# A change to a kernel

A Trainium2 kernel in raw Bass. Each change is traced through the code before it is run; then its result is given, and at the end why.

## The inputs

From the reference program:

~~~python
kernel_name = 'mk_xattn_ffn_d2_seqx_r4_22eaa5'
~~~

The reference program's inputs, by name, type and shape:

~~~text
x: float32 [4, 1024, 256]
ctx_1024: float32 [4, 77, 256]
mask_1x1xSxS2_fk1: float32 [1, 1, 1024, 77]
mask_Bx1xSxS2_bk1: bool [4, 1, 1024, 77]
L0_xattn_wq_w: float32 [256, 256]
L0_xattn_wq_b: float32 [256]
L0_xattn_wk_w: float32 [256, 256]
L0_xattn_wk_b: float32 [256]
L0_xattn_wv_w: float32 [256, 256]
L0_xattn_wv_b: float32 [256]
L0_xattn_wo_w: float32 [256, 256]
L0_xattn_wo_b: float32 [256]
L0_ffn_router: float32 [256, 8]
L0_ffn_experts_gate: float32 [8, 256, 128]
L0_ffn_experts_up: float32 [8, 256, 128]
L0_ffn_experts_down: float32 [8, 128, 256]
L0_ffn_shared_gate: float32 [256, 256]
L0_ffn_shared_up: float32 [256, 256]
L0_ffn_shared_down: float32 [256, 256]
L1_xattn_Wq: float32 [256, 256]
L1_xattn_bq: float32 [256]
L1_xattn_Wk: float32 [256, 256]
L1_xattn_bk: float32 [256]
L1_xattn_Wv: float32 [256, 256]
L1_xattn_bv: float32 [256]
L1_xattn_Wo: float32 [256, 256]
L1_xattn_bo: float32 [256]
L1_ffn_ln1_g: float32 [256]
L1_ffn_ln1_b: float32 [256]
L1_ffn_w1: float32 [1024, 256]
L1_ffn_b1: float32 [1024]
L1_ffn_ln2_g: float32 [1024]
L1_ffn_ln2_b: float32 [1024]
L1_ffn_w2: float32 [256, 1024]
L1_ffn_b2: float32 [256]
~~~

## The kernel

This version passes the check below. Parts that the changes do not touch are left out, as marked.

~~~python
from contextlib import ExitStack
import numpy as np
import concourse.bass as bass
from concourse import mybir
F32 = mybir.dt.float32
F32R = mybir.dt.float32r
BF16 = mybir.dt.bfloat16
U8 = mybir.dt.uint8
ALU = mybir.AluOpType
ACT = mybir.ActivationFunctionType
AX = mybir.AxisListType
P = 128
B, SQ, D = 4, 1024, 256
SK = 77
HEADS, DH = 16, 16
G = D // P
HG = HEADS // G
T = B * SQ // P
TB = SQ // P
CK = -(-HG * SK // P)
LASTK = HG * SK - (CK - 1) * P
QH = P // 4
PAIRS = HG // 2
ROWS_OF_HEADS = P // QH
HQ = HG // ROWS_OF_HEADS
NE, TOPK, DE, DS = 8, 2, 128, 256
CH = NE + DS // P
ST = 4
AHEAD = 2
ROWSETS, XSETS = 4, 3
NG = T // ST
GW = ST * P
ROW = D + 2 * NE
TURNS = 3
TOKENS = T * P
HALF = GW // 2
REGION = TOKENS + 2 * HALF
NH = TOPK * TOKENS // HALF + NE
NQ = NH // 2
WC = 2 * G * D + 2 * D
PIECE, RAW, SPLIT_FROM = 512, 4, 8
PIECES = CH + CH // 2
HID = 1024
KH = HID // P
QUAD = 4
# ... lines 46 to 51 stand in the diff
HUGE = 3e38
MAGIC = 1.5 * 2.0 ** 23
SCORE = DH ** -0.5
def piece(t, width):
    return bass.ds(t * width, width)
def hold(dve, sem, value, spare):
    dve.wait_ge(sem, value)
    dve.memset(spare, 0.0)
def count(eng, sem, n):
    if n > 0:
        eng.wait_ge(sem, n)
def lay_out_steps(step, lead, lag=0):
    for t in range(-lead, T + lag):
        step(t, t % 2, lambda k: 0 <= t + k < T)
def run_steps(eng, step, lead, lag=0):
    first, last = lag, T - lead
    some = lambda t: lambda k: 0 <= t + k < T
    for t in range(-lead, first):
        step(t, t % 2, some(t))
    pairs = (last - first) // 2
    with eng.Fori(0, pairs) as i:
        for u in range(2):
            step(2 * i + (first + u), (first + u) % 2, lambda k: True)
    for t in range(first + 2 * pairs, T + lag):
        step(t, t % 2, some(t))
def run_quads(step):
    lead, lag = 2, 1
    for q in range(-lead, NQ + lag):
        step(q, q // 2, q % 2, lambda k: 0 <= q + k < NQ)
def variance(dve, sb, tiles, v, s_v):
    dve.tensor_scalar(v, sb["mv"][:, tiles, 1], EPS, None, ALU.add).then_inc(s_v, 1)
def inverse_root(act, v, y, n, s_v, s_y):
    act.wait_ge(s_v, n + 1)
    act.activation(y, v, ACT.Ln).then_inc(s_y, 1)
    act.wait_ge(s_y, 2 * n + 1)
    act.activation(y, y, ACT.Exp, scale=-0.5).then_inc(s_y, 1)
def factors(dve, sb, tiles, v, y, n, s_y, s_f, to=("rs", "nm")):
    rs, nm = sb[to[0]][:, tiles], sb[to[1]][:, tiles]
    dve.wait_ge(s_y, 2 * n + 2)
    dve.tensor_tensor(rs, y, y, ALU.mult).then_inc(s_f, 1)
    dve.wait_ge(s_f, 5 * n + 1)
    dve.tensor_tensor(v, v, rs, ALU.mult).then_inc(s_f, 1)
    dve.wait_ge(s_f, 5 * n + 2)
    dve.tensor_scalar(v, v, -0.5, 1.5, ALU.mult, ALU.add).then_inc(s_f, 1)
    dve.wait_ge(s_f, 5 * n + 3)
    dve.tensor_tensor(rs, y, v, ALU.mult).then_inc(s_f, 1)
    dve.wait_ge(s_f, 5 * n + 4)
    dve.scalar_tensor_tensor(nm, sb["mv"][:, tiles, 0], -1.0, rs, ALU.mult, ALU.mult).then_inc(s_f, 1)
def open_norm(pool, sb, tiles, v, step, to):
    pool.tensor_scalar(v, sb["mv"][:, tiles, 1], EPS, None, ALU.add).then_inc(step, 1)
    pool.tensor_scalar(sb[to[1]][:, tiles], sb["mv"][:, tiles, 0], -1.0, None, ALU.mult).then_inc(step, 1)
def close_norm(pool, sb, tiles, v, powers, n, step, to):
    rs, nm = sb[to[0]][:, tiles], sb[to[1]][:, tiles]
    pool.wait_ge(step, 4 * n + 2)
    pool.tensor_tensor(rs, v, powers, ALU.pow).then_inc(step, 1)
    pool.wait_ge(step, 4 * n + 3)
    pool.tensor_tensor(nm, nm, rs, ALU.mult).then_inc(step, 1)
def keep_busy(pe, sb, bank, n):
    for _ in range(n):
        pe.matmul(bank[:, 0:P], sb["ident"][:], sb["ident"][:], start=True, stop=True, skip_group_check=True)
def norm_x(act, sb, t, done):
    act.activation(sb["ha"][:, t, :], sb["x"][:, t, :], ACT.Identity, scale=sb["rs_x"][:, t:t + 1],
                   bias=sb["nm_x"][:, t:t + 1]).then_inc(done, 1)
def offset_x(pool, sb, part):
    first, behind = OFFSETS[part:part + 2]
    own = sb["b2"][:].rearrange("p (a d) -> p a d", a=1).broadcast_to([P, behind - first, D])
    pool.dma_start(sb["x"][:, first:behind, :], own, accum_op=ALU.add).then_inc(sb["biased"][part], 16)
def scale_x(pool, sb, t, step):
    pool.tensor_tensor(sb["ha"][:, t, :], sb["ha"][:, t, :], sb["g1"][:], ALU.mult).then_inc(step, 1)
def shift_x(pool, sb, t, n, step):
    pool.wait_ge(step, n)
    pool.tensor_tensor(sb["ha"][:, t, :], sb["ha"][:, t, :], sb["c1"][:], ALU.add).then_inc(step, 1)
def largest_x(dve, sb, first, n, done):
    dve.tensor_reduce(sb["sa"][:, 0, first:first + n], sb["ha"][:, first:first + n, :], AX.X, ALU.max,
                      apply_absolute_value=True).then_inc(done, 1)
def unit_x(dve, sb, of, done):
    dve.tensor_scalar(sb["sa"][:, 1, of], sb["sa"][:, 0, of], sb["clip"][:, 0:1], 1.0 / 127.0, ALU.max,
                      ALU.mult).then_inc(done, 1)
def inverse_x(dve, sb, of, done):
    dve.reciprocal(sb["sa"][:, 2, of], sb["sa"][:, 1, of]).then_inc(done, 1)
def round_x(pool, sb, t, done):
    tile = sb["ha"][:, t, :]
    pool.tensor_scalar(tile, tile, sb["sa"][:, 2, t:t + 1], MAGIC, ALU.mult, ALU.add).then_inc(done, 1)
def diagonal(pool, sb, t, done):
    pool.tensor_scalar(sb["dg"][t % 2][:], sb["ident"][:], sb["sa"][:, 2, t:t + 1], 1.0, ALU.mult,
# ... lines 137 to 159 left out
def keys_phase(nc, dram, sb):
    with ExitStack() as ctx:
        sem = lambda n: taken(ctx, nc, sb, n + sb["tag"])
        sbt = lambda n, s, d=F32: ctx.enter_context(nc.sbuf_tensor(n + sb["tag"], s, d))
# ... lines 164 to 172 left out
        pst = lambda n, s: ctx.enter_context(nc.psum_tensor(n + sb["tag"], s, F32))
# ... lines 174 to 197 left out
        def _(pool):
# ... lines 199 to 201 left out
            pool.memset(sb["ident"][:], 0.0).then_inc(s_c, 1)
# ... lines 203 to 223 left out
            pool.affine_select(out=sb["ident"][:], in_=sb["ident"][:], compare_op=ALU.not_equal, fill=1.0,
# ... lines 225 to 237 left out
        def _(act):
# ... lines 239 to 246 left out
            for b in range(B):
# ... lines 248 to 250 left out
                act.activation(rep[b % 2][:, :, 0:HG * SK].rearrange("p g (a n) -> p g a n", n=SK),
                               c.broadcast_to([P, G, HG, SK]), ACT.Copy)
                act.activation(rep[b % 2][:, :, HG * SK:CK * P], sb["ctx"][:, :, 0:CK * P - HG * SK],
                               ACT.Copy).then_inc(s_rep, 1)
# ... lines 255 to 328 left out
def attention_phase(nc, dram, sb, layer):
    tag = sb["tag"]
    spent, sb["spent"] = sb["spent"] if layer else [], [] if layer else sb["spent"]
    with ExitStack() as ctx:
        sem = lambda n: taken(ctx, nc, sb, n + tag)
        sbt = lambda n, s, d=F32: ctx.enter_context(nc.sbuf_tensor(n + tag, s, d))
        pst = lambda n, s, d=F32: ctx.enter_context(nc.psum_tensor(n + tag, s, d))
# ... lines 336 to 367 left out
        if layer == 1:
# ... lines 369 to 373 left out
            halves = [slice(i * HID, (i + 1) * HID) for i in range(2)]
            yb = [sb["ha"][:, a * TB:(a + 1) * TB, :] for a in range(TOPK)]
            raw = [sb[n][:].rearrange("p k n -> p (k n)") for n in ("w1", "w2")]
            rounded = [sb[n][:].rearrange("p k n -> p (k n)") for n in ("q1", "q2")]
            ABS, TOTAL, ROWS = (4, 5, 6, 7), 8, (9, 11, 13, 15, 17, 19)
            SCALES, CLIPS, ROUNDS = (24, 25, 28, 29), (26, 27, 30, 31), (27, 28, 31, 32)
# ... lines 380 to 382 left out
        X, K, V, sel, MV = sb["x"], sb["K"], sb["V"], sb["sel"], sb["mv"]
# ... lines 384 to 438 left out
        def _(pool):
# ... lines 440 to 449 left out
            def bias(t):
                pool.wait_ge(normed, t + 1)
                pool.tensor_tensor(X[:, t, :], X[:, t, :], bo[:], ALU.add).then_inc(biased, 1)
# ... lines 453 to 456 left out
            def join(n, a):
# ... lines 458 to 462 left out
                pool.tensor_tensor(X[:, own, :], X[:, own, :], yb[a][:, 2 * n:2 * (n + 1), :], ALU.add).then_inc(joined, 1)
            def second_pair():
                own = X[:, AHEAD:ST, :]
# ... lines 466 to 468 left out
                for n in range(ST - AHEAD):
                    tile = X[:, AHEAD + n, :]
                    pool.tensor_tensor(tile, tile, sb["rep"][n][:, ST * D:(ST + 1) * D], ALU.add).then_inc(first_joined, 1)
            def second_half(a):
                of = X[:, ST:TB, :].rearrange("p t d -> p (t d)")
# ... lines 474 to 478 left out
            def rows_of(t):
                if t == ROWS[0]:
                    pool.wait_ge(sb["mlp_in"], 16 * len(MLP_ROWS))
                    pool.wait_ge(s_q, 2)
                    pool.tensor_scalar(sb["clip"][:], sb["wsi"][:], 1e-5, None, ALU.mult).then_inc(rows_ok, 1)
# ... lines 484 to 486 left out
                for n in range(4):
                    if t == ROWS[2 + n]:
                        row = sb[("g2", "c2")[n // 2]][:, n % 2 * 512:(n % 2 + 1) * 512]
# ... lines 490 to 534 left out
            def step(t, u, has):
# ... lines 536 to 540 left out
                if has(1):
                    bias(t + 1)
# ... lines 543 to 554 left out
        def _(pe):
            def turn_x(t, u):
                pe.wait_ge(normed, t + 1)
                count(pe, xt_sb, t)
                count(pe, pt_sb, J * (t - 3) + J - 2)
                for k in range(G):
                    mm = pe.transpose(spare_half(t)[:, k * P:(k + 1) * P], xn[u][:, k * P:(k + 1) * P], sb["ident"][:])
                mm.then_inc(xt_ps, 1)
            def queries(t, u):
                pe.wait_ge(xt_sb, t + 1)
                count(pe, masked, t)
# ... lines 566 to 571 left out
            def scores(t, u):
                pe.wait_ge(q_sb, t + 1)
                count(pe, masked, t)
# ... lines 575 to 580 left out
            def turn_p(t, u, j):
# ... lines 582 to 587 left out
                count(pe, pt_sb, J * t + j - 1)
                for n in of_chunks(j):
                    g, c = chunks[n]
                    mm = pe.transpose(pT[:, (J * t + j) % 2, (n % 4) * P:(n % 4 + 1) * P],
                                      pr[u][:, g, c * P:(c + 1) * P], sb["ident"][:])
                mm.then_inc(pt_ps, 1)
            def weigh(t, u):
                count(pe, o_norm, t)
# ... lines 596 to 608 left out
            def project(t, u):
                pe.wait_ge(o_norm, t + 1)
                count(pe, added, t)
# ... lines 612 to 615 left out
            def turn_first():
                pe.wait_ge(masked, T)
                for j in range(ST):
                    pe.wait_ge(first_normed, j + 1)
                    for k in range(G):
                        mm = pe.transpose(pS[:, j, k * P:(k + 1) * P], sb["sx"][0][:, j, k * P:(k + 1) * P], sb["ident"][:])
                    mm.then_inc(first_turned, 1)
            def head_turn():
                pe.wait_ge(masked, T)
                pe.wait_ge(x_round, 2)
                for n in range(2):
                    for k in range(G):
                        at = n * D + k * P
                        mm = pe.transpose(pS[:, 2, at:at + P], sb["ha"][:, n, k * P:(k + 1) * P], sb["ident"][:])
# ... lines 630 to 683 left out
        def _(act):
            if layer == 0:
                act.preload_act_table_set("natural_log_exp_and_others")
            def norm(t, u):
                count(act, factor_step, 4 * turned_by(t, own_norm))
                count(act, xt_ps, t - 1)
                act.activation(xn[u], X[:, t, :], ACT.Identity, scale=sb["rs"][:, t:t + 1],
                               bias=sb["nm"][:, t:t + 1]).then_inc(normed, 1)
            def xt_out(t, u):
                act.wait_ge(xt_ps, t + 1)
                count(act, q_ps, t - 1)
                act.activation(xt[u], spare_half(t), ACT.Copy).then_inc(xt_sb, 1)
            def q_out(t, u):
                act.wait_ge(q_ps, t + 1)
                count(act, scored, t - 1)
                for g in range(G):
                    last = act.activation(q[u][:, g * P:(g + 1) * P], asked(g), ACT.Identity,
                                          bias=bqkv[:, 0, g:g + 1])
                last.then_inc(q_sb, 1)
            def exp(t, u):
                act.wait_ge(shifted, t + 1)
                count(act, pt_ps, J * (t - 1))
                act.activation(pr[u][:, :, 0:NS].rearrange("p g (b n) -> p g b n", b=ROWS_OF_HEADS),
                               sm[u][:].rearrange("p (b g n) -> p g b n", b=ROWS_OF_HEADS, g=G), ACT.Exp).then_inc(exped, 1)
            def pt_out(t, u, j):
                if j == 0:
                    count(act, weighed, t - 1)
# ... lines 711 to 714 left out
                act.activation(pt[u][:, lo:lo + n, :].rearrange("p n t -> p (n t)"),
                               pT[:, (J * t + j) % 2, 0:n * P], ACT.Copy).then_inc(pt_sb, 1)
            def inverse(t, u):
# ... lines 718 to 720 left out
                act.activation(rc[u][:], rc[u][:], ACT.Exp, scale=-1.0).then_inc(recips, 1)
            def round_weights(n):
                act.wait_ge(sb["raw_in"][n % RAW], 16 * (n // RAW + 1))
                act.activation(weight_piece(sb, 0, n), raw_part(sb, n % RAW), ACT.Copy).then_inc(sb["split_high"], 1)
# ... lines 725 to 748 left out
            def norm_first(j):
                act.wait_ge(factor_step, 4 * turned_by(j, moe_norm))
                act.activation(sb["sx"][0][:, j, 0:D], X[:, j, :], ACT.Identity, scale=sb["rs"][:, j:j + 1],
                               bias=sb["nm"][:, j:j + 1]).then_inc(first_normed, 1)
            def high_first(j):
                act.wait_ge(first_turned, j + 1)
                act.activation(sb["xh_first"][opening(j)], turned_bank(j), ACT.Copy).then_inc(first_high, 1)
            def with_weights(t, u, has):
# ... lines 757 to 762 left out
                if layer == 1:
                    if t == T - 1:
                        act.wait_ge(head_turned, 1)
                        act.activation(sb["qat_first"][:].rearrange("p n k q -> p (n k q)"), pS[:, 2, :], ACT.Copy,
                                       bias=-MAGIC).then_inc(head_copied, 1)
                    if t in ABS:
                        n, half = ABS.index(t) // 2, halves[ABS.index(t) % 2]
                        act.wait_ge(sb["w_in"], 2 * 16)
                        act.activation(rounded[n][:, half], raw[n][:, half], ACT.Abs,
                                       accum_out=rowsum[:, ABS.index(t):ABS.index(t) + 1]).then_inc(s_abs, 1)
                    if t in ROUNDS:
                        n, half = ROUNDS.index(t) // 2, halves[ROUNDS.index(t) % 2]
                        act.wait_ge(s_clip, ROUNDS.index(t) + 1)
                        act.wait_ge(s_abs, len(ABS))
                        act.activation(rounded[n][:, half], raw[n][:, half], ACT.Copy, bias=-MAGIC).then_inc(w_rounded, 1)
# ... lines 778 to 781 left out
        def _(dve):
            def mask(t, u):
                dve.wait_ge(scored, t + 1)
                count(dve, exped, t - 1)
# ... lines 786 to 792 left out
            def largest(t, u):
                dve.wait_ge(masked, t + 1)
                dve.tensor_reduce(mx[u][:], sm[u][:].rearrange("p (h k) -> p h k", k=SK),
                                  AX.X, ALU.max).then_inc(maxed, 1)
# ... lines 797 to 802 left out
            def normalise(t, u):
                count(dve, projected, t - 1)
                dve.wait_ge(refined, 2 * t + 2)
                dve.scalar_tensor_tensor(ot[u][:], pO[:, 0:D], -1.0, rc[u][:], ALU.mult, ALU.mult).then_inc(o_norm, 1)
            def add(t):
                dve.wait_ge(projected, t + 1)
                dve.wait_ge(biased, t + 1)
                dve.tensor_tensor(X[:, t, :], pA[:, 0:D], X[:, t, :], ALU.add).then_inc(added, 1)
            def stats(t, u):
                dve.wait_ge(added, t + 1)
                dve.bn_stats(st[u][:], X[:, t, :]).then_inc(stated, 1)
# ... lines 814 to 821 left out
            def early_stats(t):
# ... lines 823 to 831 left out
                for n in ahead(t):
                    dve.bn_stats(early[:, n, :], X[:, n, :]).then_inc(early_st, 1)
# ... lines 834 to 837 left out
            def scales():
                dve.wait_ge(s_tot, 1)
                dve.tensor_reduce(wabs[:], pO[:, 0:4].rearrange("p (n h) -> p n h", h=2), AX.X, ALU.add).then_inc(s_q, 1)
                dve.wait_ge(s_q, 1)
                dve.tensor_scalar(sb["wsi"][:], wabs[:], 1.0 / (HID * D), 1e-5, ALU.mult, ALU.max).then_inc(s_q, 1)
                dve.wait_ge(s_q, 2)
                dve.reciprocal(wsc[:], sb["wsi"][:]).then_inc(s_q, 1)
            def quantise(t):
                if t in SCALES:
                    n, half = SCALES.index(t) // 2, halves[SCALES.index(t) % 2]
                    dve.wait_ge(s_q, 3)
                    dve.tensor_scalar(raw[n][:, half], raw[n][:, half], wsc[:, n:n + 1], 1.0, ALU.mult,
                                      ALU.min).then_inc(s_scaled, 1)
                if t in CLIPS:
                    n, half = CLIPS.index(t) // 2, halves[CLIPS.index(t) % 2]
                    dve.wait_ge(s_scaled, CLIPS.index(t) + 1)
                    dve.tensor_scalar(raw[n][:, half], raw[n][:, half], -1.0, MAGIC, ALU.max, ALU.add).then_inc(s_clip, 1)
# ... lines 855 to 915 left out
def moe_phase(nc, dram, sb):
    tag = sb["tag"]
    spent, sb["spent"] = sb["spent"], []
    with ExitStack() as ctx:
        sem = lambda n: taken(ctx, nc, sb, n + tag)
        sbt = lambda n, s, d=F32: ctx.enter_context(nc.sbuf_tensor(n + tag, s, d))
        pst = lambda n, s, d=F32: ctx.enter_context(nc.psum_tensor(n + tag, s, d))
# ... lines 923 to 990 left out
        X = sb["x"][:].rearrange("p t d -> p (t d)")
        f32 = lambda ap: ap.bitcast(F32)
        RS, NM = sb["rs"], sb["nm"]
# ... lines 994 to 1004 left out
        def _(sp):
# ... lines 1006 to 1021 left out
            for q in range(NQ):
# ... lines 1023 to 1025 left out
                for half in range(2):
                    n, to = 2 * q + half, sx[q % 2][:, half * (ST // 2):(half + 1) * (ST // 2), :]
# ... lines 1028 to 1063 left out
        def _(pe):
# ... lines 1065 to 1068 left out
            def turn(g, j):
# ... lines 1070 to 1072 left out
                for k in range(G):
                    mm = pe.transpose(pX[:, k * P:(k + 1) * P], rows[g % ROWSETS][:, j, k * P:(k + 1) * P], sb["ident"][:])
# ... lines 1075 to 1082 left out
            def route_back(g):
                pe.wait_ge(l_sb, g + 1)
                for j in range(ST):
                    mm = pe.transpose(pL[:, j * P:(j + 1) * P], lg[:, j * P:(j + 1) * P], sb["ident"][:])
# ... lines 1087 to 1113 left out
            def down(s, c):
                n = 2 * s + c
                pe.wait_ge(hl_ok, n + 3)
                if c == 0:
                    pe.wait_ge(added, s + 1)
                wh, wl = W[:, NE + c, 2 * G * D:2 * G * D + D], W[:, NE + c, 2 * G * D + D:WC]
                for j in range(ST):
                    h, l = hh[c][:, j * P:(j + 1) * P], hl[c][:, j * P:(j + 1) * P]
                    pe.matmul(pD[:, j, :], h, wh, start=(c == 0 and j % 2 == 0), stop=False, skip_group_check=True)
                    pe.matmul(pD[:, j, :], h, wl, start=False, stop=False, skip_group_check=True)
                    mm = pe.matmul(pD[:, j, :], l, wh, start=False, stop=(c == 1), skip_group_check=True)
                mm.then_inc(dn_ps, 1)
# ... lines 1126 to 1128 left out
            def group(s):
# ... lines 1130 to 1140 left out
                down(s, 0)
                turn_ahead(s, 3)
                down(s, 1)
# ... lines 1144 to 1163 left out
            down(0, 0)
            turn(2, 3)
            down(0, 1)
# ... lines 1167 to 1174 left out
            def quad_turn(q, h, u):
                pe.wait_ge(loaded[u], 32 * (h + 1))
                pe.wait_ge(q_low, 2 * q + 1)
                for k in range(G):
                    for j in range(ST):
                        mm = pe.transpose(bX[k][:, j * P:(j + 1) * P], sx[u][:, j, k * P:(k + 1) * P], sb["ident"][:])
                    mm.then_inc(q_turned, 1)
            def quad_gate_up(q, u):
# ... lines 1183 to 1185 left out
                for half in range(2):
                    own = slice(half * HALF, (half + 1) * HALF)
                    for a in range(2):
                        for k in range(G):
                            at = k * D + a * P
                            mm = three(pe, pGU[u][:, a, own], wb[u][:, half, at:at + P],
                                       wb[u][:, half, G * D + at:G * D + at + P],
# ... lines 1193 to 1244 left out
        def _(act):
# ... lines 1246 to 1249 left out
            def norm(g, j):
# ... lines 1251 to 1254 left out
                act.activation(rows[g % ROWSETS][:, j, 0:D], X[:, piece(t, D)], ACT.Identity, scale=RS[:, bass.ds(t, 1)],
                               bias=NM[:, bass.ds(t, 1)]).then_inc(normed, 1)
            def x_high(g, j):
                u = g % XSETS
                act.wait_ge(xt_ps, ST * g + j + 1)
                act.activation(xh[u][:, :, j * P:(j + 1) * P], pX[:, 0:D].rearrange("p (k n) -> p k n", k=G),
                               ACT.Copy).then_inc(xh_ok, 1)
            def logits_out(g):
                act.wait_ge(l_ps, g + 1)
                act.activation(lg[:], pL[:], ACT.Copy).then_inc(l_sb, 1)
            def replicate(b):
                c = sb["ctx"][:, :, b * SK:(b + 1) * SK].rearrange("p g (a n) -> p g a n", a=1)
                act.activation(copies[b].rearrange("p g (a n) -> p g a n", n=SK), c.broadcast_to([P, G, TURNS, SK]),
                               ACT.Copy).then_inc(s_rep, 1)
            def soft(g):
                act.wait_ge(dist, g + 1)
                act.activation(ex[:], ds_[:], ACT.Silu)
                act.activation(en[:], ds_[:], ACT.Silu, scale=-1.0).then_inc(exped, 1)
# ... lines 1273 to 1275 left out
            def high(s, c):
# ... lines 1277 to 1279 left out
                act.activation(hh[c][:], hf[c][:], ACT.Copy).then_inc(hh_ok, 1)
# ... lines 1281 to 1331 left out
            def quad_high(q, u, k):
                act.wait_ge(q_turned, 2 * q + k + 1)
                act.activation(xh[u][:, k, :], bX[k][:], ACT.Copy).then_inc(q_high, 1)
            def gate_up_weights(q, u):
                act.wait_ge(q_gated, q + 1)
                for half in range(2):
                    n = 2 * q + half
                    at = act.value_load(tab_w[0:1, n:n + 1], min_val=0, max_val=(NE - 1) * WC)
                    last = act.activation(wb[u][:, half, :], flat_w[:, bass.ds(at, 2 * G * D)], ACT.Copy)
# ... lines 1341 to 1344 left out
            def quad_hh(q, u):
                act.wait_ge(q_mixed, q + 3)
                act.wait_ge(q_down, q + 1)
                act.activation(hh[u][:], hf[u][:], ACT.Copy).then_inc(q_hh, 1)
# ... lines 1349 to 1373 left out
        def _(dve):
# ... lines 1375 to 1400 left out
            def compare(g):
# ... lines 1402 to 1405 left out
                dve.tensor_reduce(top[:], lt[:], AX.X, ALU.max).then_inc(r_chain, 1)
# ... lines 1407 to 1410 left out
            def rank_of(g):
# ... lines 1412 to 1420 left out
                dve.tensor_reduce(rank[:], gt[:], AX.X, ALU.add).then_inc(r_chain, 1)
            def choose(g):
# ... lines 1423 to 1426 left out
                dve.tensor_reduce(selb[1 - u][:, ST, :], selb[u][:].rearrange("p s e -> p e s"), AX.X,
# ... lines 1428 to 1431 left out
            def describe(g):
                r = R * g
                dve.wait_ge(exped, g + 1)
                dve.reciprocal(en[:], en[:]).then_inc(r_chain, 1)
# ... lines 1436 to 1439 left out
            def shares(g):
                r = R * g
                dve.wait_ge(r_chain, r + 11)
                dve.tensor_reduce(sums[:, 0, :], ex[:], AX.X, ALU.add).then_inc(r_chain, 1)
                dve.wait_ge(r_chain, r + 13)
                dve.reciprocal(sums[:, 1, :], sums[:, 0, :]).then_inc(r_chain, 1)
# ... lines 1446 to 1451 left out
            def addresses(g):
# ... lines 1453 to 1459 left out
                dve.tensor_reduce(place[:], chosen[:].rearrange("p a j e -> p (a j) e"), AX.X, ALU.add).then_inc(r_chain, 1)
# ... lines 1461 to 1472 left out
            def add(s):
                dve.wait_ge(dn_ps, 2 * s + 4)
                xs = X[:, bass.ds(s * (ST * D), ST * D)]
# ... lines 1476 to 1539 left out
            table([
                lambda: dve.tensor_scalar(room[:], totals, HALF / 2 - 0.5, 1.0 / HALF, ALU.add, ALU.mult),
                lambda: dve.tensor_scalar(room[:], room[:], MAGIC, None, ALU.add),
                lambda: dve.tensor_scalar(room[:], room[:], -MAGIC, None, ALU.add),
# ... lines 1544 to 1546 left out
                lambda: dve.tensor_reduce(owner[:], later[:], AX.X, ALU.add),
# ... lines 1548 to 1552 left out
                lambda: dve.tensor_reduce(offset[:], later[:], AX.X, ALU.add),
# ... lines 1554 to 1569 left out
            def meta(q, h, u):
                dve.wait_ge(loaded[u], 32 * (h + 1))
                for half in range(2):
                    n, j = 2 * q + half, slice(half * (ST // 2), (half + 1) * (ST // 2))
# ... lines 1574 to 1578 left out
                dve.tensor_reduce(of.rearrange("p (j m) -> p j m", m=2), mt[u][:], AX.X, ALU.add).then_inc(m_step, 1)
                dve.wait_ge(m_step, 4 * q + 3)
                to = of.rearrange("p (j m) -> p j m", m=2)[:, :, 1]
                dve.scalar_tensor_tensor(aside[u][:], to, 0.0, spill[:, u, :], ALU.is_equal, ALU.mult).then_inc(m_step, 1)
                dve.wait_ge(m_step, 4 * q + 4)
                dve.tensor_tensor(qidx[:, bass.ds(q * ST, ST)], to, aside[u][:], ALU.add).then_inc(q_meta, 1)
            def quad_product(q, u):
                dve.wait_ge(q_silued, q + 1)
                dve.wait_ge(q_hl, q + 1)
                dve.tensor_tensor(hf[u][:], pGU[u][:, 1, :], sg[u][:], ALU.mult).then_inc(q_mixed, 1)
            def quad_hl(q, u):
                dve.wait_ge(q_hh, q + 1)
                dve.wait_ge(q_down, q + 1)
                dve.tensor_tensor(hl[u][:], hf[u][:], f32(hh[u][:]), ALU.subtract).then_inc(q_hl, 1)
            def quad_out(q, u):
                dve.wait_ge(q_down, q + 3)
                dve.wait_ge(ys_free, q + 1)
                own = cfd[:, bass.ds(q * (ST * 2), ST * 2)].rearrange("p (j m) -> p j m", m=2)[:, :, 0:1]
                dve.tensor_tensor(ys[u][:], pD[:], own.broadcast_to([P, ST, D]), ALU.mult).then_inc(q_out, 1)
            def step(q, h, u, has):
                if has(-1):
                    quad_out(q - 1, 1 - u)
                if has(0):
                    quad_hl(q, u)
                if has(2):
                    quad_low(q + 2, u, 0)
                    quad_low(q + 2, u, 1)
                    meta(q + 2, h + 1, u)
                if has(1):
                    quad_product(q + 1, 1 - u)
            run_quads(step)
            dve.wait_ge(s_bo, 1)
            dve.tensor_tensor(bo[:], bo[:], pX[:, 0:D], ALU.add).then_inc(s_bo, 1)
            for g in range(G):
                dve.wait_ge(s_kt, g + 1)
                dve.tensor_scalar(kt[g], bK[:, g, 0:B * SK], bqkv[:, 1, g:g + 1], SCORE,
                                  ALU.add, ALU.mult).then_inc(s_kc, 1)
            def keys_of(g):
                dve.wait_ge(s_kc, g + 1)
                spread = sb["K1"][:, :, g, :].rearrange("p b (h k) -> p b h k", k=SK)
                of = kt[g].rearrange("p (b a k) -> p b a k", a=1, k=SK).broadcast_to([P, B, HQ, SK])
                own = sb["hmask"][:].rearrange("p (b h a) -> p b h a", b=1, a=1).broadcast_to([P, B, HQ, SK])
                dve.tensor_tensor(spread, of, own, ALU.mult)
            def values(b):
                dve.wait_ge(s_v, b + 1)
                own = sb["sel"][:].rearrange("p c (g w) -> p c g w", g=1).broadcast_to([P, CK, G, P // 2])
                dve.tensor_tensor(sb["V1"][:, b, :, :, :].rearrange("p g c w -> p c g w"),
                                  bV[b % 2][:, 0:CK * P].rearrange("p (c g w) -> p c g w", g=G, w=P // 2),
                                  own, ALU.mult).then_inc(s_vb, 1)
            keys_of(0)
            values(0)
            values(1)
            keys_of(1)
            values(2)
            values(3)
            dve.wait_ge(sb["y_in"][0], 16 * TOPK)
            for a in range(TOPK):
                if a > 0:
                    dve.wait_ge(joined, a)
                dve.tensor_tensor(sb["x"][:, first, :], sb["x"][:, first, :], sx[a][:, first, 0:D], ALU.add).then_inc(joined, 1)
            dve.wait_ge(joined, TOPK)
            for t in range(AHEAD):
                last = dve.bn_stats(st[:, t, :], sb["x"][:, t, :])
            last.then_inc(s_bn, 1)
            dve.wait_ge(s_bn, 1)
            for t in range(AHEAD):
                last = dve.bn_aggr(sb["mv"][:, t, :], st[:, t, :])
            last.then_inc(s_bn, 1)
            dve.wait_ge(s_bn, 2)
            variance(dve, sb, first, vf[:], s_var)
            factors(dve, sb, first, vf[:], yf[:], 0, s_y, s_f)
def mlp_phase(nc, dram, sb):
    with ExitStack() as ctx:
        sem = lambda n: ctx.enter_context(nc.semaphore(n + "_m"))
        sbt = lambda n, s, d=F32: ctx.enter_context(nc.sbuf_tensor(n + "_m", s, d))
        pst = lambda n, s, d=F32: ctx.enter_context(nc.psum_tensor(n + "_m", s, d))
        (factor_step, x_normed, x_step, x_max, x_unit, x_inverse, diag_ok, qx_ok, qat_ps, qat_sb,
         up_ps, gelu_ok, mean_ok, squared, var_ok, rooted, centred, affine, hmax_ok, hs1_ok, hs_ok, qh_ok, qct_ps, qct_sb,
         down_ps, y_ok, half_ok) = (sem(n) for n in (
             "factor_step", "x_normed", "x_step", "x_max", "x_unit", "x_inverse", "diag_ok",
             "qx_ok", "qat_ps", "qat_sb", "up_ps", "gelu_ok", "mean_ok", "squared", "var_ok", "rooted", "centred", "affine",
             "hmax_ok", "hs1_ok", "hs_ok", "qh_ok", "qct_ps", "qct_sb", "down_ps", "y_ok", "half_ok"))
        stored = sb["stored"]
# ... lines 1662 to 1674 stand in the diff
        pA = pst("pA", [P, 2, D])
        pY = pst("pY", [P, 512])
        block = ctx.enter_context(nc.Block())
        out = dram["out"].rearrange("b s d -> (b s) d")
# ... lines 1679 to 1686 stand in the diff
            for t in range(T):
                sp.wait_ge(y_ok, t + 1)
                sp.dma_start(out[t * P:(t + 1) * P, :], tile(t)).then_inc(stored, 16)
            sp.wait_ge(stored, 16 * T)
# ... lines 1691 to 1697 stand in the diff
                pool.wait_ge(x_inverse, t // QUAD)
                round_x(pool, sb, t, qx_ok)
            def turned_scale(t):
                pool.wait_ge(x_inverse, t // QUAD)
                pool.wait_ge(up_ps, t - 1)
                diagonal(pool, sb, t, diag_ok)
            def mean(t, u):
                pool.wait_ge(gelu_ok, t + 1)
                pool.tensor_scalar(col(se[u], 1), col(se[u], 0), -1.0 / HID, None, ALU.mult).then_inc(mean_ok, 1)
            def root(t, u):
                pool.wait_ge(squared, t + 1)
# ... lines 1709 to 1714 stand in the diff
                if has(2):
                    pool.wait_ge(affine, t + 3)
                if has(3):
# ... lines 1718 to 1723 stand in the diff
                if 0 <= n < len(own):
                    if (t + 5) % 2 == 0:
                        pool.wait_ge(x_normed, n + 1)
                        scale_x(pool, sb, XT + n, x_step)
                    else:
                        shift_x(pool, sb, XT + n, t + 5, x_step)
                if t == len(own) + 3:
                    pool.wait_ge(x_normed, len(own))
                    offset_x(pool, sb, len(OFFSETS) - 2)
            run(step)
        @block.tensor
        def _(pe):
            pe.wait_ge(sb["first_up"], 1)
            pe.sem_inc(qat_ps, 1)
            pe.sem_inc(up_ps, 1)
            def turn_x(p):
                count(pe, qx_ok, 2 * p + 2 - QUAD)
                count(pe, qat_sb, p)
                for n in range(2):
                    for k in range(G):
                        mm = pe.transpose(pA[:, n, k * P:(k + 1) * P], ha[:, 2 * p + n, k * P:(k + 1) * P], sb["ident"][:])
                mm.then_inc(qat_ps, 1)
            def offset(t, u):
                count(pe, diag_ok, t + 1 - READY)
                count(pe, gelu_ok, t - 1)
                for n in range(2):
                    half_row = slice(n * 512, (n + 1) * 512)
                    pe.matmul(pU[u][:, half_row], dg[u][:], sb["b1"][:, half_row], start=True, stop=False)
            def up(t, u):
                pe.wait_ge(qat_sb, t // 2 + 1)
                for n in range(2):
                    half_row = slice(n * 512, (n + 1) * 512)
                    for k in range(G):
                        mm = pe.matmul(pU[u][:, half_row], qat[t // 2 % 2][:, t % 2, k, :], sb["q1"][:, k, half_row],
                                       start=False, stop=(k == G - 1))
                mm.then_inc(up_ps, 1)
            def turn_h(t, u):
# ... lines 1761 to 1773 stand in the diff
                    turn_h(t + 1, 1 - u)
                if has(4) and t > -4:
                    up(t + 4, u)
                if t == -1:
                    down(0, 0)
                if has(5) and t > -5:
                    if (t + 5) % 2 == 0:
                        turn_x((t + 5) // 2)
                    offset(t + 5, 1 - u)
                if has(1) and t > -1:
                    down(t + 1, 1 - u)
            run(step)
        @block.scalar
        def _(act):
            act.sem_inc(qat_sb, 1)
            def x_turned(p):
                act.wait_ge(qat_ps, p + 1)
                count(act, up_ps, 2 * (p - 1))
                act.activation(qat[p % 2][:].rearrange("p n k q -> p (n k q)"), pA[:].rearrange("p n d -> p (n d)"),
# ... lines 1793 to 1799 stand in the diff
                act.activation(sq[:], ge[u][:], ACT.Square, bias=col(se[u], 0), scale=-float(HID),
                               accum_out=col(se[u], 2)).then_inc(squared, 1)
            def h_turned(t, u):
                act.wait_ge(qct_ps, t + 1)
                count(act, down_ps, t - 1)
                act.activation(qct[u][:].rearrange("p k n -> p (k n)"), pC[:], ACT.Copy, bias=-MAGIC).then_inc(qct_sb, 1)
            def gelu(t, u):
                act.wait_ge(up_ps, t + 1)
                count(act, squared, t - 1)
                count(act, centred, t - 1)
                count(act, mean_ok, t - 1)
                act.activation(ge[u][:], pU[u][:], ACT.Gelu, scale=sa[:, 1, t:t + 1],
                               accum_out=col(se[u], 0)).then_inc(gelu_ok, 1)
            def step(t, u, has):
                if has(3):
                    squares(t + 3, 1 - u)
                if has(1):
                    h_turned(t + 1, 1 - u)
                if has(4):
                    gelu(t + 4, u)
                if has(5) and t > -5 and (t + 5) % 2 == 0:
                    x_turned((t + 5) // 2)
                n = (t + 6) // 2
                if t % 2 == 0 and n < len(own):
                    if XT + n == last.start:
                        act.wait_ge(factor_step, 4)
                    norm_x(act, sb, XT + n, x_normed)
                if has(2):
                    h_rounded(t + 2, u)
            run(step)
        @block.vector
# ... lines 1831 to 1859 stand in the diff
                    return
                if phase < 2:
                    first = q * QUAD + 2 * phase
                    count(dve, x_step, 2 * (first + 2 - XT))
                    largest_x(dve, sb, first, 2, x_max)
                elif phase == 2:
                    dve.wait_ge(x_max, 2 * q)
                    unit_x(dve, sb, slice(q * QUAD, (q + 1) * QUAD), x_unit)
                else:
# ... lines 1869 to 1885 stand in the diff
        dram["slots"] = nc.dram_tensor("slots", (NE * REGION, ROW), F32).ap()
        dram["mixed"] = nc.dram_tensor("mixed", (1 + TOPK * TOKENS + 2 * GW, D), F32).ap()
        def keep(name, shape, dt=F32):
            sb[name] = ctx.enter_context(nc.sbuf_tensor(name, shape, dt))
        keep("x", [P, T, D])
        keep("mv", [P, T, 2])
        keep("rs", [P, T])
        keep("nm", [P, T])
        keep("ident", [P, P])
        keep("ones", [P, P])
        keep("hm8", [P, HG])
        keep("hmask", [P, HQ])
        keep("kmask", [P, CK, HG])
        keep("sel", [P, CK, P // 2])
        keep("lower", [P, NE, NE])
        keep("tri", [P, P])
        keep("tok_i", [P, T], mybir.dt.int32)
        keep("nth_i", [P, NH], mybir.dt.int32)
        keep("spill_i", [P, 2, ST], mybir.dt.int32)
        keep("ctx", [P, G, B * SK])
        keep("m1", [P, T, SK], U8)
        keep("wsi", [P, 2])
        for name in ("m0_in", "moe_in", "mlp_in", "w_in", "split_high", "split_low", "stored", "first_up"):
            sb[name] = ctx.enter_context(nc.semaphore(name))
        sb["x_in"] = [ctx.enter_context(nc.semaphore(f"x_in{b}")) for b in range(B)]
        sb["raw_in"] = [ctx.enter_context(nc.semaphore(f"raw_in{n}")) for n in range(RAW)]
        sb["moved"] = [[ctx.enter_context(nc.semaphore(f"moved{u}_{j}")) for j in range(ST)] for u in range(ROWSETS)]
        sb["out_moved"] = [ctx.enter_context(nc.semaphore(f"out_moved{n}")) for n in range(2)]
        sb["got"] = [[ctx.enter_context(nc.semaphore(f"got{a}_{b}")) for b in range(B)] for a in range(TOPK)]
        sb["att_in"] = [ctx.enter_context(nc.semaphore(f"att_in{n}")) for n in range(2)]
        sb["biased"] = [ctx.enter_context(nc.semaphore(f"biased{n}")) for n in range(len(OFFSETS) - 1)]
        for name in ("aw", "bqkv", "bo"):
            sb[name] = [None, None]
        def attention_weights(stack, layer):
            for name, shape in (("aw", [P, G, 4 * D]), ("bqkv", [P, 3, G]), ("bo", [P, D])):
                sb[name][layer] = stack.enter_context(nc.sbuf_tensor(f"{name}{layer}", shape, F32))
        def attention(layer):
            with ExitStack() as att:
                sb["tag"] = f"_a{layer}"
                own = lambda n, shape: att.enter_context(nc.sbuf_tensor(n, shape, F32))
                if layer == 0:
                    sb["K"], sb["V"] = own("K0", [P, B, G, HQ * SK]), own("V0", [P, B, G, CK, P // 2])
                    sb["mask"] = own("mask0", [P, TB, SK])
                    keys_phase(nc, dram, sb)
                else:
                    sb["K"], sb["V"] = sb["K1"], sb["V1"]
                    sb["mask"] = own("mask1", [P, T, SK])
                    sb["w1"], sb["w2"] = own("w1", [P, G, HID]), own("w2", [P, KH, D])
                attention_phase(nc, dram, sb, layer)
        keep("K1", [P, B, G, HQ * SK])
        keep("V1", [P, B, G, CK, P // 2])
        sb["rep"] = [ctx.enter_context(nc.sbuf_tensor(f"rep{i}", [P, G * CK * P], F32)) for i in range(2)]
        sb["sx"] = [ctx.enter_context(nc.sbuf_tensor(f"sx{i}", [P, ST, ROW], F32)) for i in range(2)]
        sb["y_in"] = [ctx.enter_context(nc.semaphore(f"first_in{n}")) for n in range(3)]
        attention_weights(ctx, 1)
        moe = ExitStack()
        sb["rt"] = moe.enter_context(nc.sbuf_tensor("rt", [P, G, NE], F32))
        sb["W"] = moe.enter_context(nc.sbuf_tensor("W", [P, CH, WC], F32R))
        for name, shape in (("wrh", [P, G, P]), ("wrl", [P, G, P]), ("xh_first", [P, G, GW]), ("xl_first", [P, G, GW])):
            sb[name] = moe.enter_context(nc.sbuf_tensor(name, shape, F32R))
        with ExitStack() as first:
            attention_weights(first, 0)
            attention(0)
        sb["tag"] = "_f0"
        moe_phase(nc, dram, sb)
        moe.close()
        for name, w in zip(MLP_ROWS, (D, D, HID, HID, HID, D)):
            keep(name, [P, w])
        keep("ha", [P, T, D])
        keep("sa", [P, 3, T])
        keep("clip", [P, 2])
        keep("rs_x", [P, T])
        keep("nm_x", [P, T])
        sb["dg"] = [ctx.enter_context(nc.sbuf_tensor(f"dg{n}", [P, P], F32)) for n in range(2)]
        keep("qat_first", [P, 2, G, P], BF16)
        keep("q1", [P, G, HID], BF16)
        keep("q2", [P, KH, D], BF16)
        sb["pS"] = ctx.enter_context(nc.psum_tensor("pS", [P, 4, 512], F32))
        attention(1)
        mlp_phase(nc, dram, sb)
def kernel(**inputs):
# ... lines 1967 to 1969 left out
    keep = {
# ... lines 1971 to 1987 left out
        "b1": a["L1_ffn_b1"].reshape(1, HID), "g2": a["L1_ffn_ln2_g"].reshape(1, HID),
        "c2": a["L1_ffn_ln2_b"].reshape(1, HID), "b2": a["L1_ffn_b2"].reshape(1, D),
# ... lines 1990 to 2000 left out
~~~

## The check

Each version is built for the chip and then run in the instruction-level simulator with its race detector on. The run must end, and the outputs must be finite and agree with the reference within bounds. A version can fail by a data race, a semaphore race, a deadlock, NaN or inf, wrong values, a read of memory that it has not written, or a refusal by the build. The simulator fills memory that was never written with NaN and refuses most reads of bytes that still belong to an earlier tile. The race detector takes semaphore waits and drains, with what follows from them, as order. Queue order serves between TensorE's matmuls and transposes, except in the row-tile case below; on another engine it does not order a compute instruction's write after an earlier compute instruction's read, whatever the distance. It also counts as data races, when nothing orders them, two engines on one PSUM bank and 32-partition quadrant, reads included; two matmuls from different row tiles of one tiling mode into one bank and quadrant; and two Pool instructions in which different Q7 cores both read or both write the same 16 partitions, the cores being counted from each operand's start partition. A wait on an engine's compute instruction covers its earlier compute instructions. Most reads of SBUF or PSUM bytes last written under another tensor's name are refused, padding included.

## Change 1, to the kernel above

~~~diff
--- before.py
+++ after.py
@@ -46,6 +46,7 @@
 READY = 2
 XT = T - 10
 OFFSETS = (0, TB, 2 * TB, XT, T)
+HSETS, SSETS = 3, 4
 MLP_ROWS = ("g1", "c1", "b1", "g2", "c2", "b2")
 EPS = 1e-5
 NEG = -1e9
@@ -1662,13 +1663,14 @@
         ha, sa, dg = sb["ha"], sb["sa"], sb["dg"]
         last = slice(T - ST, T)
         vr, powers = sbt("var", [P, ST]), sbt("powers", [P, ST])
+        minus = sbt("minus", [P, 1])
         own = range(XT, T)
         qat = [sb["qat_first"], sbt("qat_second", [P, 2, G, P], BF16)]
         ge = [sbt(f"ge{i}", [P, HID]) for i in range(2)]
-        hn = [sbt(f"hn{i}", [P, HID]) for i in range(2)]
+        hn = [sbt(f"hn{i}", [P, HID]) for i in range(HSETS)]
         sq = sbt("sq", [P, HID])
         se = [sbt(f"se{i}", [P, 8]) for i in range(2)]
-        sc = [sbt(f"sc{i}", [P, 8]) for i in range(2)]
+        sc = [sbt(f"sc{i}", [P, 8]) for i in range(SSETS)]
         qct = [sbt(f"qct{i}", [P, KH, P], BF16) for i in range(2)]
         pU = [sb["pS"][:, 2 * i:2 * i + 2, :].rearrange("p b n -> p (b n)") for i in range(2)]
         pC = pst("pC", [P, HID])
@@ -1679,8 +1681,9 @@
         LEAD = 6
         tile = lambda t: sb["x"][:, t, :]
         col = lambda s, n: s[:, n:n + 1]
-        def run(step):
-            for t in range(-LEAD, T):
+        half = lambda t: pY[:, t % 2 * D:(t % 2 + 1) * D]
+        def run(step, lag=0):
+            for t in range(-LEAD, T + lag):
                 step(t, t % 2, lambda k: 0 <= t + k < T)
         @block.sync
         def _(sp):
@@ -1691,7 +1694,8 @@
         @block.gpsimd
         def _(pool):
             pool.memset(powers[:], -0.5).then_inc(half_ok, 1)
-            pool.wait_ge(half_ok, 1)
+            pool.memset(minus[:], -1.0).then_inc(half_ok, 1)
+            pool.wait_ge(half_ok, 2)
             open_norm(pool, sb, last, vr[:], factor_step, ("rs_x", "nm_x"))
             close_norm(pool, sb, last, vr[:], powers[:], 0, factor_step, ("rs_x", "nm_x"))
             def rounded(t):
@@ -1709,6 +1713,15 @@
                 pool.tensor_scalar(col(se[u], 3), col(se[u], 2), 1.0 / HID ** 3, EPS, ALU.mult, ALU.add).then_inc(var_ok, 1)
                 pool.wait_ge(var_ok, t + 1)
                 pool.tensor_tensor(col(se[u], 4), col(se[u], 3), powers[:, 0:1], ALU.pow).then_inc(rooted, 1)
+            def unit_h(t):
+                own = sc[t % SSETS]
+                pool.wait_ge(hmax_ok, t + 1)
+                pool.tensor_scalar(col(own, 1), col(own, 0), sb["clip"][:, 1:2], 1.0 / 127.0, ALU.max,
+                                   ALU.mult).then_inc(hs1_ok, 1)
+            def inverse_h(t):
+                own = sc[t % SSETS]
+                pool.wait_ge(hs1_ok, t + 1)
+                pool.tensor_tensor(col(own, 2), col(own, 1), minus[:], ALU.pow).then_inc(hs_ok, 1)
             def step(t, u, has):
                 if has(3):
                     mean(t + 3, 1 - u)
@@ -1718,6 +1731,9 @@
                     root(t + 3, 1 - u)
                 if has(7) and t + 7 >= QUAD:
                     rounded(t + 7)
+                if has(2):
+                    unit_h(t + 2)
+                    inverse_h(t + 2)
                 if has(6) and t + 6 >= READY:
                     turned_scale(t + 6)
                 n = (t + 5) // 2
@@ -1761,13 +1777,13 @@
                 pe.wait_ge(qh_ok, t + 1)
                 count(pe, qct_sb, t)
                 for k in range(KH):
-                    mm = pe.transpose(pC[:, k * P:(k + 1) * P], hn[u][:, k * P:(k + 1) * P], sb["ident"][:])
+                    mm = pe.transpose(pC[:, k * P:(k + 1) * P], hn[t % HSETS][:, k * P:(k + 1) * P], sb["ident"][:])
                 mm.then_inc(qct_ps, 1)
             def down(t, u):
                 pe.wait_ge(qct_sb, t + 1)
-                count(pe, y_ok, t)
+                count(pe, y_ok, t - 1)
                 for k in range(KH):
-                    mm = pe.matmul(pY[:, 0:D], qct[u][:, k, :], sb["q2"][:, k, :], start=(k == 0), stop=(k == KH - 1))
+                    mm = pe.matmul(half(t), qct[u][:, k, :], sb["q2"][:, k, :], start=(k == 0), stop=(k == KH - 1))
                 mm.then_inc(down_ps, 1)
             def step(t, u, has):
                 if has(1):
@@ -1793,7 +1809,8 @@
                                ACT.Copy, bias=-MAGIC).then_inc(qat_sb, 1)
             def h_rounded(t, u):
                 act.wait_ge(hs_ok, t + 1)
-                act.activation(hn[u][:], hn[u][:], ACT.Copy, bias=MAGIC, scale=col(sc[u], 2)).then_inc(qh_ok, 1)
+                own = hn[t % HSETS][:]
+                act.activation(own, own, ACT.Copy, bias=MAGIC, scale=col(sc[t % SSETS], 2)).then_inc(qh_ok, 1)
             def squares(t, u):
                 act.wait_ge(gelu_ok, t + 1)
                 count(act, squared, t)
@@ -1831,29 +1848,24 @@
         def _(dve):
             def centre(t, u):
                 dve.wait_ge(mean_ok, t + 1)
-                count(dve, qct_ps, t - 1)
-                dve.scalar_tensor_tensor(hn[u][:], ge[u][:], col(se[u], 1), sb["g2"][:],
+                count(dve, qct_ps, t + 1 - HSETS)
+                dve.scalar_tensor_tensor(hn[t % HSETS][:], ge[u][:], col(se[u], 1), sb["g2"][:],
                                          ALU.add, ALU.mult).then_inc(centred, 1)
             def scale(t, u):
                 dve.wait_ge(rooted, t + 1)
                 dve.wait_ge(centred, t + 1)
-                dve.scalar_tensor_tensor(hn[u][:], hn[u][:], col(se[u], 4), sb["c2"][:],
+                own = hn[t % HSETS][:]
+                dve.scalar_tensor_tensor(own, own, col(se[u], 4), sb["c2"][:],
                                          ALU.mult, ALU.add).then_inc(affine, 1)
-            def largest_h(t, u):
+            def largest_h(t):
                 dve.wait_ge(affine, t + 1)
-                dve.tensor_reduce(col(sc[u], 0), hn[u][:], AX.X, ALU.max, apply_absolute_value=True).then_inc(hmax_ok, 1)
-            def unit_h(t, u):
-                dve.wait_ge(hmax_ok, t + 1)
-                dve.tensor_scalar(col(sc[u], 1), col(sc[u], 0), sb["clip"][:, 1:2], 1.0 / 127.0, ALU.max,
-                                  ALU.mult).then_inc(hs1_ok, 1)
-            def inverse_h(t, u):
-                dve.wait_ge(hs1_ok, t + 1)
-                dve.reciprocal(col(sc[u], 2), col(sc[u], 1)).then_inc(hs_ok, 1)
-            def result(t, u):
+                dve.tensor_reduce(col(sc[t % SSETS], 0), hn[t % HSETS][:], AX.X, ALU.max,
+                                  apply_absolute_value=True).then_inc(hmax_ok, 1)
+            def result(t):
                 dve.wait_ge(down_ps, t + 1)
                 if t in OFFSETS:
                     dve.wait_ge(sb["biased"][OFFSETS.index(t)], 16)
-                dve.scalar_tensor_tensor(tile(t), pY[:, 0:D], col(sc[u], 1), tile(t), ALU.mult, ALU.add).then_inc(y_ok, 1)
+                dve.scalar_tensor_tensor(tile(t), half(t), col(sc[t % SSETS], 1), tile(t), ALU.mult, ALU.add).then_inc(y_ok, 1)
             def units(t):
                 q, phase = (t + 10) // QUAD, (t + 10) % QUAD
                 if not 1 <= q < T // QUAD:
@@ -1869,17 +1881,15 @@
                     dve.wait_ge(x_unit, q)
                     inverse_x(dve, sb, slice(q * QUAD, (q + 1) * QUAD), x_inverse)
             def step(t, u, has):
-                if has(0):
-                    result(t, u)
+                if has(-1):
+                    result(t - 1)
                 units(t)
                 if has(2):
                     scale(t + 2, u)
-                    largest_h(t + 2, u)
-                    unit_h(t + 2, u)
-                    inverse_h(t + 2, u)
+                    largest_h(t + 2)
                 if has(3):
                     centre(t + 3, 1 - u)
-            run(step)
+            run(step, 1)
 def build(nc, dram):
     with ExitStack() as ctx:
         sb = {"spent": []}
~~~

### Trace

**Step 1. The hunks, in order.**
- Constants: `HSETS, SSETS = 3, 4`.
- Buffers: new `minus` [P,1]; `hn` goes from 2 to 3 sets of 4096 bytes per partition; `sc` from 2 to 4 sets of 32 bytes.
- `half(t)` picks columns 0-255 or 256-511 of `pY`. `run` gains `lag`.
- Pool prologue: memset of `minus`, and the `half_ok` wait becomes 2.
- Pool: `unit_h` and `inverse_h` move here from the Vector engine, with semaphores `hmax_ok`, `hs1_ok`, `hs_ok`. The reciprocal becomes pow with -1. They are called for t+2.
- PE: `turn_h` reads `hn[t % HSETS]`. `down` writes `half(t)`, and its wait drops from `y_ok >= t` to `y_ok >= t - 1`.
- Scalar engine: `h_rounded` uses `hn[t % HSETS]` and `sc[t % SSETS]`.
- Vector engine: `centre`, `scale`, `largest_h` and `result` take the new indices, and `centre` waits `qct_ps >= t + 1 - HSETS`. `result(t - 1)` runs in step t, with lag 1.

**Step 2. Space and operands.** The growth is 4096 + 64 + a few bytes, plus padding. The large kept tensors are `x` and `ha` at 32768 each, MLP rows 15360, `V1` 10240, `rep` 10240, `sx` 8704, `aw` 8192, `q1` and `q2` 4096 each, and `K1` 4928. With the small ones they come to roughly 143 KB, and the phase adds about 30 KB. That is far from the roughly 208 KiB usable. The Pool operands `sc`, `clip` and `minus` all lie in SBUF. The pow form of `tensor_tensor` is already printed in `root`, with [P,1] columns.

**Step 3. Is `minus` written before it is read?** `pool.memset(minus[:], -1.0).then_inc(half_ok, 1)` is followed by `pool.wait_ge(half_ok, 2)`. Both memsets precede every later Pool instruction, so `inverse_h` reads -1.0. The pow gives 1/x of a value that the clip keeps positive.

**Step 4. Does rotating `hn` over three sets hold?** `centre(3)` writes set 0 and waits `qct_ps >= 1`. `turn_h(0)` supplies that as its own increment after reading set 0. `h_rounded(0)` precedes it through `qh_ok`. In the middle, `centre(10)` writes set 1 and waits 8, which `turn_h(7)` meets; 7 % 3 = 1. At the end, `centre(31)` also uses set 1 and waits 29, from `turn_h(28)`; 28 % 3 = 1. These accesses are ordered.

**Step 5. Does rotating `sc` over four sets hold?** `result(t)` reads column 1 of `sc[t % 4]` in Vector step t+1. The next writer of that column is Pool `unit_h(t + 4)`, which waits `hmax_ok >= t + 5`. `largest_h(t + 4)` runs in Vector step t+2, behind `result(t)`, and a wait on an engine's compute instruction covers its earlier compute instructions. Column 0: `largest_h(t + 4)` overwrites what `unit_h(t)` read. `unit_h(t)` is covered by `hs_ok`, then `qh_ok`, `qct_ps`, `qct_sb`, `down_ps`, and `result(t)` waits `down_ps >= t + 1`. For column 2, `h_rounded(t)` lies on the same chain ahead of `inverse_h(t + 4)`. All columns are ordered.

**Step 6. Can the moved Pool work close a cycle?** Pool step t waits `affine >= t + 3`, and then `hmax_ok >= t + 3` in `unit_h(t + 2)`. Vector step t produces both, after `result(t - 1)`. That result needs `down(t - 1)`, issued in PE step t-2. PE step t-2 needs `offset(t + 3)`, hence `diag_ok` from Pool `turned_scale(t + 3)` in Pool step t-3. It also needs `turn_h(t - 1)`, hence `h_rounded(t - 1)`, whose `hs_ok` comes from Pool step t-3. `scale(t + 2)` needs `rooted` from `root(t + 2)` in Pool step t-1. Every dependency goes to an earlier step, so no cycle appears. The last `result(31)` runs at t = 32 through lag 1, and the store's `y_ok >= 32` is reached.

**Step 7. Which bank do the two halves of `pY` occupy?** `pY = pst("pY", [P, 512])` in float32 is 2048 bytes per partition. The Trainium skill's PSUM page gives a bank as exactly 2 KiB. So `half(0)` at bytes 0-1023 and `half(1)` at bytes 1024-2047 share one bank, on all four quadrants. Data is safe as far as bytes go: a `start=True` in one half clears written-bits over the whole bank, but the other half's group is complete by queue order. That page also says an engine pair on one bank and quadrant collides even at disjoint columns, so order is needed here.

**Step 8. Is `result(t - 1)` ordered against `down(t)`?** First trips: `down(0)` is issued in PE step -1 and `down(1)` in PE step 0. `count(pe, y_ok, t - 1)` with t = 1 gives n = 0, so no wait is issued. `result(0)` waits `down_ps >= 1` and reads `half(0)` in Vector step 1. After `down(0)` completes, PE may run `down(1)` into `half(1)` while the Vector engine reads. Middle trip: `down(10)` waits `y_ok >= 9`, covering results 0 to 8, while `result(9)` reads the bank. Last: `down(31)` waits 30 and `result(30)` is uncovered.

**Step 9. Does some other wait order them?** What precedes `down(t)` on PE, up to step t-1:
- `qct_sb >= t + 1` leads through `qct_ps`, `qh_ok`, `hs_ok`, `hs1_ok`, `hmax_ok` to `largest_h(t)`, in Vector step t-2. The latest result there is `result(t - 3)`.
- `offset(t + 4)` waits `gelu_ok >= t + 3`; `gelu(t + 2)` waits `centred >= t + 1`, from `centre(t)` in Vector step t-3.
- `diag_ok` for t+4 comes from Pool step t-2, whose `affine >= t + 1` is Vector step t-2.
- `qx_ok` reaches `x_inverse` with q = (t + 5) // 4, produced in Vector step 4q - 7, at most t-2.

`result(t - 1)` sits in Vector step t, later than all of these. In the reverse direction, `result(t - 1)` waits only `down_ps >= t`, which excludes `down(t)`. Its earlier Vector instructions in steps up to t-1 include `largest_h(t + 1)` and `centre(t + 2)`. `centre(t + 2)` waits `qct_ps >= t`, and `mean_ok` reaches `gelu(t + 2)`, which needs `up(t + 2)` from PE step t-2. `units` waits on `x_step`, `x_max` and `x_unit`, none of which comes from `down(t)`. Nothing orders the pair either way. The old `count(pe, y_ok, t)` was that order.

**Step 10. Weighing.** Rotation, space, the new Pool operands and progress all close. The pair `down(t)` against `result(t - 1)`, a PE write and a Vector read of one PSUM bank, lacks an ordering semaphore from t = 1 on. The check counts it as a data race whatever the columns. No other fault was found ahead of it, so the forecast is a PSUM bank race.

Verdict before the run: it fails with a data race (chance of passing: 4 in 100).

### Result

The version failed with a data race.

~~~text
PsumBankConflict: PSUM bank conflict (core 0): PE WRITE(pY_m) and the earlier DVE READ(pY_m) both use PSUM bank 7, partitions 0-31, and nothing orders them: the earlier instruction is DVE instruction #1205 and engine PE is only synchronized with DVE instructions through #1199.
Prior Instruction I-17027 : DVE TensorScalarPtr wait:S[biased0]>=16 out=[dt.float32@x_set:[[8192, 128], [1, 256]]] in=[dt.float32@pY_m_set:[[512, 128], [1, 256]], dt.float32@sc0_m_set+1:[[8, 128], [1, 1]], dt.float32@x_set:[[8192, 128], [1, 256]]] op0=AluOpType.mult reverse0=False op1=AluOpType.add reverse1=False apply_transpose=False is_tensor_scalar_addr=False is_scalar_tensor_tensor=True is_tensor_tensor_scan=False negate_second_output=False  update:S[y_ok_m]++1
Current Instruction I-15599 :  PE Matmult wait:S[qct_sb_m]>=2 out=[dt.float32@pY_m_set+256:[[512, 128], [1, 256]]] in=[dt.bfloat16@q2_set:[[2048, 128], [1, 256]], dt.bfloat16@qct1_m_set:[[1024, 128], [1, 128]]] start_tensor_calc=True stop_tensor_calc=False tile_size=(128, 128) tile_position=(0, 0) 
~~~

## Trying a fix

Steps 7 to 9 found it. `down(1)`, the matmul at `pY_m_set+256` behind `qct_sb_m>=2`, meets `result(0)`, DVE #1205 reading `pY_m` in bank 7, while PE is synchronized only through #1199. `down(t)` must again wait for `result(t - 1)`: `y_ok >= t`.

~~~diff
--- before.py
+++ after.py
@@ -1782,5 +1782,5 @@
             def down(t, u):
                 pe.wait_ge(qct_sb, t + 1)
-                count(pe, y_ok, t - 1)
+                count(pe, y_ok, t)
                 for k in range(KH):
                     mm = pe.matmul(half(t), qct[u][:, k, :], sb["q2"][:, k, :], start=(k == 0), stop=(k == KH - 1))
~~~

`down(t)` now follows every earlier read of the bank, and `result(t)` still waits `down_ps >= t + 1`. The new risk is a cycle, since `result(t - 1)` sits in Vector step t. It needs `down(t - 1)` and `centre(t + 2)`, hence `up(t + 2)`; both matmuls stand in PE step t-2, ahead of `down(t)` in step t-1. No space changes. Remaining doubt is a hidden fault or the accuracy of the Pool `pow`. Chance of passing: 90 in 100.

The patched version passed the check.

The run confirms that `count(pe, y_ok, t)` orders the pair and closes no cycle. The patch cures the fault. It gives up the overlap of `down(t)` with `result(t - 1)`, so `half(t)` still alternates columns but no longer buys that overlap. The lag, the moved Pool work and the `hn` and `sc` rotation stay; no run tested these hunks alone.

## Why change 1 failed

The deciding rule is in the Trainium skill's PSUM page and in the stated check: two engines on one bank and quadrant need an order, even at disjoint columns.

Before the change, `count(pe, y_ok, t)` held `down(t)` behind `result(t - 1)`.

A run on a chip could go wrong too if the two overlap in time: the PSUM page measures a TensorE write overlapping a VectorE read as `PSUM_COLLISION` with mostly wrong data read. No chip run of this kernel is shown.

The trace in hindsight. Steps 7 to 9 decided it, and the message names the pair that they found.

Step 6 is false in "Every dependency goes to an earlier step". Pool step t waits for `affine` from Vector step t, `h_rounded(t + 2)` in scalar step t waits for `hs_ok` from Pool step t, and `down(t + 1)` in PE step t waits for `h_turned(t + 1)` in scalar step t. These edges stay within a step.

Step 9's "waits only `down_ps >= t`" leaves out the wait for `biased` that `result` makes for the tiles in `OFFSETS`; the message prints it as `biased0`. The reported race shows that this wait does not order the pair, so the conclusion of step 9 stands.

The race report does not settle the absence of a cycle in the failing version. The patched version keeps the `hn` and `sc` rotation, the Pool work and the lag, and it passes the simulator.

To carry over. When a PSUM tile is double-buffered by columns and the writer's wait is relaxed by one turn, compute whether the halves lie in different banks; inside one 2 KiB bank, on a shared 32-partition quadrant, TensorE's next write must still be ordered after the other engine's previous read, by a direct wait or by a chain of waits.
